# A change to a kernel

A Trainium2 kernel in raw Bass. Each change is traced through the code before it is run; then its result is given, and at the end why.

## The inputs

From the reference program:

~~~python
kernel_name = 'mk_xattn_ffn_d2_seqx_r8_36dc61'
~~~

The reference program's inputs, by name, type and shape:

~~~text
x: float32 [4, 256, 256]
ctx_512: float32 [4, 256, 64]
L0_xattn_Wq: float32 [64, 64]
L0_xattn_Wk: float32 [64, 64]
L0_xattn_gamma_raw: float32 []
L0_ffn_norm1_w: float32 [256]
L0_ffn_norm2_w: float32 [256]
L0_ffn_wq: float32 [256, 2048]
L0_ffn_wk: float32 [256, 512]
L0_ffn_wv: float32 [256, 512]
L0_ffn_wo: float32 [2048, 256]
L0_ffn_gate_w: float32 [256, 8]
L0_ffn_w1: float32 [8, 256, 512]
L0_ffn_w3: float32 [8, 256, 512]
L0_ffn_w2: float32 [8, 512, 256]
L1_ffn_ln1_w: float32 [256]
L1_ffn_wq: float32 [256, 2048]
L1_ffn_wk: float32 [256, 512]
L1_ffn_wv: float32 [256, 512]
L1_ffn_wo: float32 [2048, 256]
L1_ffn_ln2_w: float32 [256]
L1_ffn_gate_w: float32 [256, 8]
L1_ffn_w1: float32 [8, 256, 1024]
L1_ffn_w2: float32 [8, 1024, 256]
L1_ffn_w3: float32 [8, 256, 1024]
~~~

## The kernel

This version passes the check below. Parts that the changes do not touch are left out, as marked.

~~~python
from contextlib import ExitStack
import numpy as np
import concourse.bass as bass
from concourse import mybir
F32 = mybir.dt.float32
I32 = mybir.dt.int32
U32 = mybir.dt.uint32
BF16 = mybir.dt.bfloat16
F32R = mybir.dt.float32r
ALU = mybir.AluOpType
ACT = mybir.ActivationFunctionType
AX_X = mybir.AxisListType.X
P = 128
NB, S, D = 4, 256, 256
CD = 64
NT = NB * S // P
KB = D // P
TS = S // P
EPS = 1e-5
TOPK_SIM = int(S * 0.3)
ROUNDS = -(-TOPK_SIM // 8)
GH, GD = 4, 16
XKV, XG, XD = 8, 4, 8
# ... lines 24 to 26 left out
NE = 8
CF = 256
NSLOT = (2 * NB * S + NE * (P - 1)) // P
EW = KB * 2 * CF + CF // P * D
CHUNK_W = NE * EW
NEG = -1.0e30
QW, KW = 2048, 512
OB = QW // P
WK0, WV0, WO0 = KB * QW, KB * (QW + KW), KB * (QW + 2 * KW)
WA = WO0 + OB * D
# ... lines 37 to 53 stand in the diff
def constants():
    c = np.zeros((P, C_END), np.float32)
    c[:, C_ID:C_ID + P] = np.eye(P)
    c[:, C_TRI:C_TRI + P] = np.triu(np.ones((P, P)), 1)
# ... lines 58 to 70 left out
    c[:, C_THR:C_THR + NT] = P * np.arange(NT)
    c[:, C_TILE:C_TILE + 24] = np.arange(24)
    c[:, C_HALF:C_HALF + 2 * NT] = -0.5
    return c
# ... lines 75 to 243 stand in the diff
                              g[source][:, at, :].rearrange("p o d -> p (o d)"))
class Norm:
    def __init__(self, nc, g, sem, tag, source, mode, weight=None, banks=()):
        self.nc, self.g, self.source, self.mode, self.weight, self.banks = nc, g, source, mode, weight, banks
# ... lines 248 to 252 left out
        self.first = NT + {"ln": 1, "rms": 3, "ln+rms": 4}[mode]
        self.scaled = self.first + {"ln": 1, "rms": 0, "ln+rms": 3}[mode]
        self.end = self.scaled + NT
# ... lines 256 to 260 left out
        qd, con, nc = self.g["qd"], self.g["con"], self.nc
# ... lines 262 to 268 left out
        mv, qd, xn, src = (g[k] for k in ("mv", "qd", "xn", self.source))
# ... lines 270 to 316 left out
                    mm = self.nc.tensor.transpose(self.g["bank"][self.banks[q * KB + k]][:, j * P:(j + 1) * P],
                                                  self.g["xn"][:, 4 * q + j, k * P:(k + 1) * P],
                                                  self.g["con"][:, C_ID:C_ID + P])
                mm.then_inc(self.turned, 1)
    def scalar(self, act):
        for q in range(NT // 4):
            for k in range(KB):
                w = W_N + self.weight * KB + k
                act.wait_ge(self.turned, q * KB + k + 1)
                self.nc.scalar.activation(self.g["yT"][:, k, q * 4 * P:(q + 1) * 4 * P],
                                          self.g["bank"][self.banks[q * KB + k]][:], ACT.Copy,
                                          scale=self.g["sm"][:, w:w + 1]).then_inc(self.in_yt, 1)
    def keep(self, act, free, value):
        if self.mode == "ln+rms":
            qd = self.g["qd"]
            act.wait_ge(self.steps, self.end)
            act.wait_ge(free, value)
            for t in range(NT):
                self.nc.scalar.activation(self.g["y"][:, t, :], self.g[self.source][:, t, :], ACT.Identity,
                                          scale=qd[:, 2, t:t + 1], bias=qd[:, 6, t:t + 1]).then_inc(self.kept, 1)
# ... lines 337 to 362 stand in the diff
        return self.number[job] % 2
    def uses(self, *job):
        return self.number[job] // 2
    def take(self, *job):
        return sorted(self.number[j] for j in self.number if j[0] in "KQ").index(self.number[job])
def split_high(nc, g, act, n, p):
    act.wait_ge(g["wa_loaded"][p], 16 * (n + 1))
    at = slice(PIECES[p], PIECES[p] + PIECE)
    nc.scalar.activation(g["whi"][:, at], g["wraw"][:, at], ACT.Copy).then_inc(g["w_hi"], 1)
def split_low(nc, g, engine, n, p):
# ... lines 373 to 379 stand in the diff
    G = NB * U
    group = lay.heads // lay.kv
# ... lines 382 to 385 left out
    ring = Ring(lay)
# ... lines 387 to 396 left out
    prT = [scratch(f"{tag}_pT{i}", [P, 2, W]) for i in range(2)]
    nmax = [scratch(f"{tag}_nmax{i}", [P, 4]) for i in range(3)]
# ... lines 399 to 404 stand in the diff
    kept = sem(f"{tag}_kept")
    yb_hi = sem(f"{tag}_yb_hi")
    yb_lo = sem(f"{tag}_yb_lo")
    q_full = [sem(f"{tag}_q_full{i}") for i in range(2)]
    q_free = [sem(f"{tag}_q_free{i}") for i in range(2)]
    taken = sem(f"{tag}_taken")
    roped = sem(f"{tag}_roped") if lay.rope else None
    s_mm = sem(f"{tag}_s_mm")
# ... lines 413 to 424 left out
    psQ, psS, psT, psO, psW = [bank[0], bank[7]], bank[1:3], bank[3:5], bank[5], bank[6]
    PIECE_Q, PIECE_O = 3, 5
    CH = 10
    def ready(*job):
        if lay.rope:
# ... lines 430 to 441 stand in the diff
                for k in range(KB):
                    for t in range(TS):
                        mm = nc.tensor.transpose(ps[:, k * S + t * P:k * S + (t + 1) * P], xr[:, t, k * P:(k + 1) * P], ident)
                mm.then_inc(q_full[ring.bank("X", b)], 1)
            def project(job, b, columns, first):
                ps = enter(*job)
                pe.wait_ge(yb_lo, b + 1)
                pe.wait_ge(q_free[ring.bank("X", b)], ring.uses("X", b) + 1)
# ... lines 450 to 460 left out
            def keys(b, n):
                project(("K", b, n), b, 2 * hd, 2 * n * hd)
            def queries(u):
                project(("Q", u), u // U, 2 * hd, 2 * (u % U) * hd)
            def value_rows(b, t):
                ps = enter("V", b, t)
                for k in range(KB):
                    for wp, xp in TERMS:
                        mm = nc.tensor.matmul(ps[:], yb[b % 2][xp][:, k, t * P:(t + 1) * P],
                                              wat[wp][:, WV0 + k * KW:WV0 + (k + 1) * KW],
                                              start=(k == 0 and wp + xp == 0), stop=(k == KB - 1 and wp == 1))
                mm.then_inc(q_full[ring.bank("V", b, t)], 1)
            def scores(u):
                pe.wait_ge(*ready("Q", u))
                for i in range(2):
                    if u >= 1:
                        pe.wait_ge(s_rd, 4 * u - 2 + 2 * i)
                    kv = (2 * (u % U) + i) // group
                    keysT = kT[u // U % 2]
# ... lines 480 to 486 left out
                    mm.then_inc(s_mm, 1)
# ... lines 488 to 517 left out
            def output(u):
# ... lines 519 to 525 left out
                for t in range(TS):
                    for i in range(HB):
                        c = at * HB + i
                        for wp, xp in TERMS:
                            mm = nc.tensor.matmul(psW[:, t * D:(t + 1) * D], oT[u % 3][xp][:, i * S + t * P:i * S + (t + 1) * P],
                                                  wat[wp][:, WO0 + c * D:WO0 + (c + 1) * D],
# ... lines 532 to 537 stand in the diff
            for t in range(TS):
                value_rows(0, t)
# ... lines 540 to 559 stand in the diff
                    values(u - 3)
# ... lines 561 to 563 left out
        def _(act):
            def normalize(b):
                act.wait_ge(chain, CH * (b + 1))
                for t in range(TS):
                    if b >= 1:
                        act.wait_ge(q_full[ring.bank("X", b - 1)], ring.uses("X", b - 1) + 1)
                    nc.scalar.activation(xr[:, t, :], x[:, b * TS + t, :], ACT.Identity, scale=coef[:, 6, t:t + 1],
                                         bias=coef[:, 8, t:t + 1]).then_inc(rows, 1)
                for t in range(TS):
                    nc.scalar.activation(y[:, b * TS + t, :], x[:, b * TS + t, :], ACT.Identity, scale=coef[:, 1, t:t + 1],
                                         bias=coef[:, 7, t:t + 1]).then_inc(kept, 1)
            def features(b):
                act.wait_ge(q_full[ring.bank("X", b)], ring.uses("X", b) + 1)
                if b >= 2:
                    act.wait_ge(q_full[ring.bank("Q", (b - 1) * U - 1)], ring.uses("Q", (b - 1) * U - 1) + 1)
                for k in range(KB):
                    w = W_N + 2 * lay.n * KB + k
                    nc.scalar.activation(yb[b % 2][0][:, k, :], psQ[ring.bank("X", b)][:, k * S:(k + 1) * S], ACT.Copy,
                                         scale=sm[:, w:w + 1]).then_inc(yb_hi, 1)
            def value_rows(b, t):
                j = ring.bank("V", b, t)
                act.wait_ge(q_full[j], ring.uses("V", b, t) + 1)
                if b >= 2 and t == 0:
                    act.wait_ge(o_mm, U * (b - 1))
                nc.scalar.activation(v[b % 2][:, t, :], psQ[j][:], ACT.Copy).then_inc(q_free[j], 1)
# ... lines 589 to 596 left out
            def turned(u):
                for i in range(2):
# ... lines 599 to 601 left out
                    nc.scalar.activation(prT[u % 2][:, i, :], psT[i][:, 0:W], ACT.Copy).then_inc(t_sb, 1)
            def high_output(u):
                act.wait_ge(o_mm, u + 1)
# ... lines 605 to 610 stand in the diff
            normalize(0)
            features(0)
            for t in range(TS):
                value_rows(0, t)
            if lay.n == 1:
# ... lines 616 to 632 stand in the diff
                    high_output(u - 3)
        def dest(job):
            if job[0] == "Q":
# ... lines 636 to 638 left out
        def _(pool):
            half = con[:, C_HALF:C_HALF + TS]
            def coefficients(b):
# ... lines 642 to 664 left out
                nc.gpsimd.tensor_tensor(c[8], c[9], c[6], ALU.mult).then_inc(chain, 1)
            def divide(u):
                pool.wait_ge(inv, u + 1)
                r = rinv[u % 3].rearrange("p (i r) -> p i r", i=2)
                for k, (c0, n, _) in enumerate(PARTS):
                    p = pr[u % 3][:, :, c0:c0 + n]
                    nc.gpsimd.tensor_tensor(p, p, r[:, :, k:k + 1].to_broadcast([P, 2, n]), ALU.mult).then_inc(p_ok, 1)
            def rope(*job):
                if lay.rope:
                    m = ring.take(*job)
# ... lines 675 to 680 stand in the diff
                    split_low(nc, g, nc.gpsimd, 1, p)
            for n in range(KU):
                rope("K", 0, n)
# ... lines 684 to 705 stand in the diff
                j = ring.bank("X", b)
                for k in range(KB):
                    w = W_N + 2 * lay.n * KB + k
                    dve.wait_ge(yb_hi, KB * (b + 1))
                    lo = nc.vector.scalar_tensor_tensor(out=yb[b % 2][1][:, k, :], in0=psQ[j][:, k * S:(k + 1) * S],
                                                        scalar=sm[:, w:w + 1], in1=yb[b % 2][0][:, k, :].bitcast(F32),
                                                        op0=ALU.mult, op1=ALU.subtract)
                    lo.then_inc(q_free[j] if k == KB - 1 else yb_lo, 1)
# ... lines 714 to 758 left out
            def add_output(b):
                dve.wait_ge(kept, TS * (b + 1))
                dve.wait_ge(out_mm, U * (b + 1))
                yt = y[:, b * TS:(b + 1) * TS, :].rearrange("p t d -> p (t d)")
                nc.vector.tensor_tensor(yt, yt, psW[:], ALU.add).then_inc(w_rd, 1)
# ... lines 764 to 770 stand in the diff
            for n in range(KU):
# ... lines 772 to 777 stand in the diff
                    low_output(u - 4)
# ... lines 779 to 782 left out
                if 1 <= u < G + 1:
# ... lines 784 to 797 stand in the diff
    rep = [scratch(f"k_rep{b}", [P, XKV * S]) for b in range(NB)]
    part = [scratch(f"k_part{b}", [P, XKV * S // 2]).bitcast(BF16) for b in range(NB)]
    loaded = [sem(f"k_loaded{b}") for b in range(NB)]
    rounded = sem("k_rounded")
    left = sem("k_left")
    stored = sem("k_stored")
    def fetch(sp):
        for b in range(NB):
            sp.dma_start(rep[b], g["ctx_rep_in"][b]).then_inc(loaded[b], 16)
# ... lines 807 to 811 left out
    def scalar(act, first, end):
        for n in range(first, end):
# ... lines 814 to 817 left out
            nc.scalar.activation(part[b], rep[b], ACT.Copy).then_inc(rounded, 1)
    def vector(dve, first, end):
        for n in range(first, end):
            b = n % NB
            mask = con[:, C_M1:C_M1 + 1] if n < NB else con[:, C_M2:C_M2 + 1]
            dve.wait_ge(loaded[b], 16)
            dve.wait_ge(rounded, n + 1)
            if n >= NB:
                dve.wait_ge(left, b + 1)
            nc.vector.scalar_tensor_tensor(out=rep[b] if n < NB else part[b], in0=part[b], scalar=mask, in1=rep[b],
# ... lines 828 to 833 stand in the diff
    best = scratch(f"{tag}_best", [P, NT, 8])
# ... lines 835 to 838 left out
    before = scratch(f"{tag}_before", [P, NT + 1, NE])
# ... lines 840 to 842 left out
    end = scratch(f"{tag}_end", [P, NE])
# ... lines 844 to 860 left out
    norm = Norm(nc, g, sem, f"m{lay.n}", "y", "rms", 2 * lay.n + 1, banks=(2, 3, 4, 5))
# ... lines 862 to 865 left out
        def _(sp):
            if lay.n == 0:
                fetch_keys(sp)
            sp.dma_start(g["ring"][:, 0:CHUNK_W], g["wm_in"][lay.n][0]).then_inc(g["ring_loaded"][lay.n], 16)
            if lay.n == 0:
                store_keys(sp)
# ... lines 872 to 939 left out
        def _(act):
            norm.scalar(act)
            if lay.n == 0:
                round_keys(act, 0, 3)
            act.wait_ge(step, BEFORE["gap"])
            nc.scalar.activation(wgt[:, 2, :], gap, ACT.Exp).then_inc(exp_ok, 1)
            if lay.n == 0:
                round_keys(act, 3, 2 * NB)
# ... lines 948 to 966 left out
        def _(pool):
            norm.pool(pool)
            pool.wait_ge(norm.steps, norm.end)
            for k in range(2):
                pool.wait_ge(slot_ok, k + 1)
                for t in range(NT):
                    nc.gpsimd.indirect_dma_start(
                        g["xs_dram"][lay.n], bass.IndirectOffsetOnAxis(ap=slot[k][:, t:t + 1], axis=0),
                        xn[:, t, :], None).then_inc(sent, 16)
            pool.wait_ge(sent, 2 * NT * 16)
def expert_phase(nc, g, sem, scratch, lay):
    con, sm, bank, ring, offs = (g[k] for k in ("con", "sm", "bank", "ring", "offs"))
    tag, NS, C = f"e{lay.n}", lay.steps, lay.chunks
    ident = con[:, C_ID:C_ID + P]
# ... lines 981 to 1005 left out
    stored = sem(f"{tag}_stored")
    loaded = g["ring_loaded"][lay.n]
# ... lines 1008 to 1026 left out
        def _(pool):
            pool.wait_ge(turned, KB * len(GROUPS))
            nc.gpsimd.memset(acc, 0.0).then_inc(cleared, 1)
# ... lines 1030 to 1098 left out
            def take(s, par):
                act.wait_ge(hidt_mm, s + 1)
                if not isinstance(s, int) or s >= 2:
                    act.wait_ge(dn_mm, s - 1)
                nc.scalar.activation(hidT[par].rearrange("p k t -> p (k t)"), psT[par][:, 0:CF], ACT.Copy).then_inc(hidt_sb, 1)
# ... lines 1104 to 1155 left out
def combine_phase(nc, g, sem, scratch, lay):
# ... lines 1157 to 1160 left out
    add = sem(f"{tag}_add")
    stored = sem(f"{tag}_stored")
    with nc.Block() as block:
        @block.gpsimd
        def _(pool):
            for t in range(NT):
                for k in range(2):
                    nc.gpsimd.indirect_dma_start(
                        rows[k][:, t, :], None, g["ys_dram"][lay.n],
                        bass.IndirectOffsetOnAxis(ap=slot[k][:, t:t + 1], axis=0)).then_inc(got[k][t // 2], 16)
        @block.vector
        def _(dve):
# ... lines 1173 to 1175 left out
            for q in range(NT // 2):
# ... lines 1177 to 1183 left out
                if lay.n == 0:
                    for t in (2 * q, 2 * q + 1):
                        dve.wait_ge(add, n - 1 + t % 2)
                        tile_stats(nc, g, "x", t)
        if lay.n == 1:
            @block.sync
            def _(sp):
                for q in range(NT // 2):
                    sp.wait_ge(add, NT + 4 * (q + 1))
# ... lines 1193 to 1198 stand in the diff
    pT = [scratch(f"x_pT{i}", [P, TS, 2, 2 * S]) for i in range(4)]
    xq = scratch("x_xq", [P, NT * XKV * W2 // 2]).bitcast(BF16).rearrange("p (t h c) -> p t h c", t=NT, c=XR)
    high = scratch("x_high", [P, NT * D // 2]).bitcast(BF16).rearrange("p (t d) -> p t d", t=NT)
# ... lines 1202 to 1205 left out
    add = [scratch(f"x_add{i}", [P, 8 * TS, XD]) for i in range(2)]
# ... lines 1207 to 1209 left out
    ident = scratch("x_ident", [P, P], BF16)
# ... lines 1211 to 1213 left out
    loaded = sem("x_loaded")
# ... lines 1215 to 1221 left out
    s_mm = sem("x_s_mm")
# ... lines 1223 to 1230 left out
    psS, psP, psT, psO, psU = bank[0:2], bank[2:4], bank[4], bank[5], bank[6]
    psT = psT[:].bitcast(BF16)
    UNITS = NB * XKV
    norm = Norm(nc, g, sem, "nx", "x", "ln")
# ... lines 1235 to 1475 left out
def program(nc, x_in, ctx_t, ctx_tok, ctx_rep, wqk, small, const, wa0, wa1, wm0, wm1, out):
    ctx = ExitStack()
    with ctx:
        def sb(name, shape, dt=F32):
            return ctx.enter_context(nc.sbuf_tensor(name, shape, dt))
        def sem(name):
            return ctx.enter_context(nc.semaphore(name))
        g = {
# ... lines 1484 to 1493 stand in the diff
            "qd": sb("qd", [P, 8, NT]),
            "slot": [sb(f"slot{k}", [P, NT], U32) for k in range(2)],
            "wgt": sb("wgt", [P, 3, NT]),
# ... lines 1497 to 1499 left out
            "xs_dram": [nc.dram_tensor(f"xs{n}", (NSLOT * P, D), F32, kind="Internal").ap() for n in range(2)],
            "ys_dram": [nc.dram_tensor(f"ys{n}", (NSLOT * P, D), F32, kind="Internal").ap() for n in range(2)],
            "keys_dram": nc.dram_tensor("keys", (NB, P, XKV, S), BF16, kind="Internal").ap(),
            "wa_loaded": [sem(f"wa_loaded{p}") for p in range(len(PIECES))],
# ... lines 1504 to 1508 left out
        def phase(f, *args, give_back=False):
            with ExitStack() as own:
# ... lines 1511 to 1514 left out
                f(nc, g, own_sem if give_back else sem,
                  lambda name, shape, dt=F32: own.enter_context(nc.sbuf_tensor(name, shape, dt))[:], *args)
# ... lines 1517 to 1519 left out
                        def _(pool):
                            for s in sems:
                                pool.sem_clear(s)
        for n, lay in enumerate(LAYERS):
            with ExitStack() as shared:
                base = -(-nc.sbuf_base // 32) * 32
                g["wlo"] = shared.enter_context(nc.sbuf_tensor(f"wlo{n}", [P, WA], F32R))[:]
                g["wraw"] = nc.alloc_sbuf_tensor_at(f"wraw{n}", [P, WA], F32, offset=base)[:]
# ... lines 1528 to 1536 stand in the diff
                phase(expert_phase, lay)
            phase(combine_phase, lay)
def kernel(**inputs):
# ... lines 1540 to 1555 left out
    ctx_t = ctx2.T
# ... lines 1557 to 1566 left out
        "x_in": tiles(inputs["x"].reshape(NB * S, D)), "ctx_t": ctx_t, "ctx_tok": tiles(ctx2), "ctx_rep": rep,
# ... lines 1568 to 1572 left out
    for name, a in data.items():
        arrays[name] = np.ascontiguousarray(a)
        args.append(nc.dram_tensor(name, a.shape, F32, kind="ExternalInput").ap())
# ... lines 1576 to 1579 left out
~~~

## The check

Each version is built for the chip and then run in the instruction-level simulator with its race detector on. The run must end, and the outputs must be finite and agree with the reference within bounds. A version can fail by a data race, a semaphore race, a deadlock, NaN or inf, wrong values, a read of memory that it has not written, or a refusal by the build. The simulator fills memory that was never written with NaN and refuses most reads of bytes that still belong to an earlier tile. The race detector takes semaphore waits and drains, with what follows from them, as order. Queue order serves between TensorE's matmuls and transposes, except in the row-tile case below; on another engine it does not order a compute instruction's write after an earlier compute instruction's read, whatever the distance. It also counts as data races, when nothing orders them, two engines on one PSUM bank and 32-partition quadrant, reads included; two matmuls from different row tiles of one tiling mode into one bank and quadrant; and two Pool instructions in which different Q7 cores both read or both write the same 16 partitions, the cores being counted from each operand's start partition. A wait on an engine's compute instruction covers its earlier compute instructions. Most reads of SBUF or PSUM bytes last written under another tensor's name are refused, padding included.

## Change 1, to the kernel above

~~~diff
--- before.py
+++ after.py
@@ -37,17 +37,17 @@
 PIECE = KB * 2 * KW
 PIECES = (WK0, 0, PIECE, WO0, WO0 + PIECE)
 class Layer:
-    def __init__(self, n, heads, kv, f, rope, act, x_at, k_at, v_at):
+    def __init__(self, n, heads, kv, f, rope, act, a_at, m_at, x_at, k_at, v_at):
         self.n, self.heads, self.kv, self.rope, self.act = n, heads, kv, rope, act
-        self.x_at, self.k_at, self.v_at = x_at, k_at, v_at
+        self.a_at, self.m_at, self.x_at, self.k_at, self.v_at = a_at, m_at, x_at, k_at, v_at
         self.hd = QW // heads
         self.units = heads // 2
         self.kunits = kv // 2
         self.scale = float(1.0 / np.sqrt(self.hd))
         self.chunks = f // CF
         self.steps = self.chunks * NSLOT
-LAYERS = [Layer(0, 16, 4, 512, True, ACT.Silu, 2, (3, 4), (5, 6)),
-          Layer(1, 32, 8, 1024, False, ACT.Relu, 5, (7, 8, 9, 10), (11, 12))]
+LAYERS = [Layer(0, 16, 4, 512, True, ACT.Silu, 3, 3, 5, (6, 9), (7, 8)),
+          Layer(1, 32, 8, 1024, False, ACT.Relu, None, 3, 5, (7, 8, 9, 10), (11, 12))]
 C_ID, C_TRI, C_ONE, C_MASK, C_COS, C_SIN = 0, 128, 256, 384, 640, 896
 C_GM, C_IOTA, C_THR, C_TILE, C_HALF, C_M1, C_M2, C_END = 1152, 1156, 1164, 1172, 1196, 1212, 1213, 1214
 W_N, W_G, W_GAM, W_END = 0, 8, 40, 41
@@ -75,169 +75,6 @@
 def load_pieces(sp, g, layer):
     for p, at in enumerate(PIECES):
         sp.dma_start(g["wraw"][:, at:at + PIECE], g["wa_in"][layer][:, at:at + PIECE]).then_inc(g["wa_loaded"][p], 16)
-def graph_phase(nc, g, sem, scratch):
-    x, con, sm, mv, qd, bank = g["x"], g["con"], g["sm"], g["mv"], g["qd"], g["bank"]
-    ident = con[:, C_ID:C_ID + P]
-    qk = scratch("g_qk", [CD, 2 * S])
-    sim = [[scratch(f"g_sim{i}_{u}", [P, S]) for u in range(TS)] for i in range(2)]
-    sig = [[scratch(f"g_sig{i}_{u}", [P, S]) for u in range(TS)] for i in range(2)]
-    left = [scratch(f"g_left{u}", [P, S]) for u in range(TS)]
-    top = [scratch(f"g_top{u}", [P, ROUNDS, 8]) for u in range(TS)]
-    stat = scratch("g_stat", [P, NT, 6])
-    gam = scratch("g_gam", [P, 3])
-    norm = scratch("g_norm", [P, TS, D])
-    ctx_t = scratch("g_ctxT", [CD, NB * S])
-    wqk = scratch("g_wqk", [CD, 2 * CD])
-    loaded = sem("g_loaded")
-    x_in = sem("g_x_in")
-    zeroed = sem("g_zeroed")
-    stored = sem("g_stored")
-    gate = sem("g_gate")
-    stats = sem("g_stats")
-    rstd = sem("g_rstd")
-    q_mm = sem("g_q_mm")
-    q_sb = sem("g_q_sb")
-    s_mm = sem("g_s_mm")
-    s_sb = sem("g_s_sb")
-    pick = sem("g_pick")
-    a_t = sem("g_a_t")
-    mix = sem("g_mix")
-    psS = [bank[1:3], bank[4:6]]
-    QK = TS * (2 * ROUNDS - 1) + TS
-    MX = 2 * TS + 2
-    with nc.Block() as block:
-        @block.sync
-        def _(sp):
-            sp.dma_start(wqk[:], g["wqk_in"]).then_inc(loaded, 16)
-            sp.dma_start(ctx_t[:], g["ctx_t_in"]).then_inc(loaded, 16)
-            sp.dma_start(con[:], g["const_in"]).then_inc(loaded, 16)
-            sp.dma_start(sm[:], g["small_in"]).then_inc(x_in, 16)
-            sp.dma_start(x[:], g["x_in"]).then_inc(x_in, 16)
-            load_pieces(sp, g, 0)
-            sp.wait_ge(zeroed, 1)
-            for n in range(2):
-                sp.dma_start(g["xs_dram"][n].rearrange("(t p) d -> p t d", p=P),
-                             g["zero"][:].rearrange("p (o d) -> p o d", o=1).to_broadcast([P, NSLOT, D])
-                             ).then_inc(stored, 16)
-            sp.wait_ge(stored, 32)
-        @block.gpsimd
-        def _(pool):
-            nc.gpsimd.memset(g["zero"][:], 0.0).then_inc(zeroed, 1)
-            pool.wait_ge(loaded, 48)
-            pool.wait_ge(stats, 2 * NT + 1)
-            nc.gpsimd.tensor_tensor(qd[:, 1, :], qd[:, 0, :], con[:, C_HALF:C_HALF + NT], ALU.pow).then_inc(rstd, 1)
-            for p in range(len(PIECES)):
-                split_low(nc, g, nc.gpsimd, 0, p)
-        @block.tensor
-        def _(pe):
-            pe.wait_ge(loaded, 48)
-            def similarities(b):
-                pe.wait_ge(q_sb, 2 * b)
-                nc.tensor.matmul(bank[0][:, 0:S], wqk[:], ctx_t[:, b * S:(b + 1) * S],
-                                 start=True, stop=True).then_inc(q_mm, 1)
-                pe.wait_ge(q_sb, 2 * b + 2)
-                if b >= 2:
-                    pe.wait_ge(s_sb, (b - 1) * 2 * TS)
-                for u in range(TS):
-                    nc.tensor.matmul(psS[b % 2][u][:, 0:S], qk[:, u * P:(u + 1) * P], qk[:, S:2 * S],
-                                     start=True, stop=True).then_inc(s_mm, 1)
-            similarities(0)
-            for b in range(NB):
-                if b + 1 < NB:
-                    similarities(b + 1)
-                pe.wait_ge(pick, (b + 1) * QK)
-                pe.wait_ge(mix, b * MX)
-                for u in range(TS):
-                    for v in range(TS):
-                        mm = nc.tensor.transpose(bank[3][:, v * S + u * P:v * S + (u + 1) * P],
-                                                 left[u][:, v * P:(v + 1) * P], ident)
-                mm.then_inc(a_t, 1)
-        @block.scalar
-        def _(act):
-            scale = float(1.0 / (np.sqrt(GD) * GH))
-            for b in range(NB):
-                act.wait_ge(q_mm, b + 1)
-                act.wait_ge(s_mm, b * TS)
-                for i in range(2):
-                    nc.scalar.activation(qk[:, i * S:(i + 1) * S], bank[0][i * CD:(i + 1) * CD, 0:S],
-                                         ACT.Copy).then_inc(q_sb, 1)
-                for u in range(TS):
-                    act.wait_ge(s_mm, b * TS + u + 1)
-                    if b >= 2:
-                        act.wait_ge(pick, (b - 1) * QK)
-                    nc.scalar.activation(sim[b % 2][u][:], psS[b % 2][u][:, 0:S], ACT.Copy, scale=scale).then_inc(s_sb, 1)
-                    nc.scalar.activation(sig[b % 2][u][:], psS[b % 2][u][:, 0:S], ACT.Sigmoid, scale=scale).then_inc(s_sb, 1)
-                if b == 0:
-                    act.wait_ge(x_in, 32)
-                    nc.scalar.activation(gam[:, 0:1], sm[:, W_GAM:W_GAM + 1], ACT.Sigmoid).then_inc(gate, 1)
-                if b == 1:
-                    for p in range(len(PIECES)):
-                        split_high(nc, g, act, 0, p)
-        @block.vector
-        def _(dve):
-            def normalizers():
-                dve.wait_ge(x_in, 32)
-                for t in range(NT):
-                    nc.vector.bn_stats(stat[:, t, :], x[:, t, :]).then_inc(stats, 1)
-                for t in range(NT):
-                    dve.wait_ge(stats, t + 1)
-                    nc.vector.bn_aggr(mv[:, t, :], stat[:, t, :]).then_inc(stats, 1)
-                dve.wait_ge(stats, 2 * NT)
-                nc.vector.tensor_scalar(qd[:, 0, :], mv[:, :, 1], EPS, None, ALU.add).then_inc(stats, 1)
-                dve.wait_ge(gate, 1)
-                nc.vector.tensor_scalar(gam[:, 1:2], gam[:, 0:1], -1.0, 1.0, ALU.mult, ALU.add).then_inc(stats, 1)
-                nc.vector.tensor_scalar(gam[:, 2:3], gam[:, 0:1], 0.5, None, ALU.mult).then_inc(stats, 1)
-                dve.wait_ge(rstd, 1)
-                dve.wait_ge(stats, 2 * NT + 3)
-                nc.vector.tensor_scalar(qd[:, 2, :], qd[:, 1, :], gam[:, 1:2], None, ALU.mult).then_inc(stats, 1)
-                dve.wait_ge(stats, 2 * NT + 4)
-                nc.vector.scalar_tensor_tensor(out=qd[:, 3, :], in0=mv[:, :, 0], scalar=-1.0, in1=qd[:, 2, :],
-                                               op0=ALU.mult, op1=ALU.mult).then_inc(stats, 1)
-                dve.wait_ge(stats, 2 * NT + 5)
-            for b in range(NB):
-                n = 0
-                dve.wait_ge(s_sb, (b + 1) * (2 * TS))
-                dve.wait_ge(a_t, b)
-                for r in range(ROUNDS):
-                    for u in range(TS):
-                        dve.wait_ge(pick, b * QK + max(n - 1, 0))
-                        nc.vector.max(top[u][:, r, :], (sim[b % 2] if r == 0 else left)[u][:]).then_inc(pick, 1)
-                        n += 1
-                    for u in range(TS):
-                        if r < ROUNDS - 1:
-                            dve.wait_ge(pick, b * QK + n - 1)
-                            nc.vector.match_replace(left[u][:], top[u][:, r, :], (sim[b % 2] if r == 0 else left)[u][:],
-                                                    NEG).then_inc(pick, 1)
-                            n += 1
-                last = (TOPK_SIM - 1) % 8
-                for u in range(TS):
-                    dve.wait_ge(pick, b * QK + n - 1)
-                    nc.vector.scalar_tensor_tensor(out=left[u][:], in0=sim[b % 2][u][:], scalar=top[u][:, ROUNDS - 1, last:last + 1],
-                                                   in1=sig[b % 2][u][:], op0=ALU.is_ge, op1=ALU.mult).then_inc(pick, 1)
-                    n += 1
-                assert n == QK
-                if b == 0:
-                    normalizers()
-                for u in range(TS):
-                    dve.wait_ge(mix, b * MX)
-                    nc.vector.tensor_scalar(norm[:, u, :], x[:, b * TS + u, :],
-                                            qd[:, 2, b * TS + u:b * TS + u + 1], qd[:, 3, b * TS + u:b * TS + u + 1],
-                                            ALU.mult, ALU.add).then_inc(mix, 1)
-                dve.wait_ge(a_t, b + 1)
-                dve.wait_ge(mix, b * MX + TS)
-                pair = norm[:].rearrange("p t d -> p (t d)")
-                nc.vector.scalar_tensor_tensor(out=pair, in0=bank[3][:], scalar=gam[:, 2:3], in1=pair,
-                                               op0=ALU.mult, op1=ALU.add).then_inc(mix, 1)
-                dve.wait_ge(mix, b * MX + TS + 1)
-                for u in range(TS):
-                    nc.vector.scalar_tensor_tensor(out=norm[:, u, :], in0=left[u][:], scalar=gam[:, 2:3],
-                                                   in1=norm[:, u, :], op0=ALU.mult, op1=ALU.add).then_inc(mix, 1)
-                dve.wait_ge(mix, b * MX + 2 * TS + 1)
-                xb = x[:, b * TS:(b + 1) * TS, :].rearrange("p t d -> p (t d)")
-                nc.vector.tensor_tensor(xb, xb, pair, ALU.add).then_inc(mix, 1)
-                dve.wait_ge(mix, (b + 1) * MX)
-                for u in range(TS):
-                    tile_stats(nc, g, "x", b * TS + u)
 def tile_stats(nc, g, source, tile):
     at = slice(tile, tile + 1) if isinstance(tile, int) else bass.ds(tile, 1)
     return nc.vector.bn_stats(g["stat"][:, at, :].rearrange("p o s -> p (o s)"),
@@ -337,26 +174,24 @@
 class Ring:
     def __init__(self, lay):
         self.number = {}
-        for u in range(-2, NB * lay.units):
-            if u == -2:
-                self.batch(lay, 0, None)
+        for t in range(-1, NB * lay.units):
+            if 0 <= t and t + 2 < NB * lay.units:
+                self.place("Q", t + 2)
+            for c in range(NB):
+                at = t - (c - 1) * lay.units
+                if lay.a_at is not None and (t == -1 if c == 0 else at == lay.a_at):
+                    self.place("A", c)
+                if t == -1 if c == 0 else at == lay.x_at:
+                    self.place("X", c)
+                for n in range(lay.kunits):
+                    if t == -1 if c == 0 else at == lay.k_at[n]:
+                        self.place("K", c, n)
+                for n in range(TS):
+                    if t == -1 if c == 0 else at == lay.v_at[n]:
+                        self.place("V", c, n)
+            if t == -1:
                 self.place("Q", 0)
                 self.place("Q", 1)
-            elif u >= 0:
-                if u + 2 < NB * lay.units:
-                    self.place("Q", u + 2)
-                b, at = divmod(u, lay.units)
-                if b + 1 < NB:
-                    self.batch(lay, b + 1, at)
-    def batch(self, lay, b, at):
-        if at in (None, lay.x_at):
-            self.place("X", b)
-        for n in range(lay.kunits):
-            if at in (None, lay.k_at[n]):
-                self.place("K", b, n)
-        for t in range(TS):
-            if at in (None, lay.v_at[t]):
-                self.place("V", b, t)
     def place(self, *job):
         self.number[job] = len(self.number)
     def bank(self, *job):
@@ -373,7 +208,7 @@
     engine.wait_ge(g["w_hi"], n * len(PIECES) + p + 1)
     at = slice(PIECES[p], PIECES[p] + PIECE)
     engine.tensor_tensor(g["wlo"][:, at], g["wraw"][:, at], g["whi"][:, at].bitcast(F32), ALU.subtract).then_inc(g["w_lo"][p], 1)
-def attention_phase(nc, g, sem, scratch, lay):
+def front_phase(nc, g, sem, scratch, lay):
     x, y, con, sm, bank, mv = (g[k] for k in ("x", "y", "con", "sm", "bank", "mv"))
     ident = con[:, C_ID:C_ID + P]
     tag, hd, U, KU = f"a{lay.n}", lay.hd, lay.units, lay.kunits
@@ -399,6 +234,37 @@
     total = [scratch(f"{tag}_sum{i}", [P, 4]) for i in range(3)]
     rinv = [scratch(f"{tag}_rinv{i}", [P, 4]) for i in range(3)]
     idle = scratch(f"{tag}_idle", [P, 1])
+    if lay.n == 0:
+        gam = scratch("g_gam", [P, 3])
+        gstat = scratch("g_stat", [P, NT, 6])
+        gmv = scratch("g_mv", [P, NT, 2])
+        gq = scratch("g_q", [P, 5, NT])
+        sim = scratch("g_sim", [P, NB, TS * S])
+        sig = scratch("g_sig", [P, NB, TS * S])
+        left = [scratch(f"g_left{i}", [P, TS * S]) for i in range(2)]
+        top = scratch("g_top", [P, TS, ROUNDS, 8])
+        xg = scratch("g_xg", [P, TS * D])
+        ctx_t = scratch("g_ctxT", [CD, NB * S])
+        wqk = scratch("g_wqk", [CD, 2 * CD])
+        qk = scratch("g_qk", [CD, 2, NB * S])
+        loaded = sem("g_loaded")
+        con_in = sem("g_con_in")
+        x_in = sem("g_x_in")
+        zeroed = sem("g_zeroed")
+        stored = sem("g_stored")
+        gate = sem("g_gate")
+        stats = sem("g_stats")
+        rstd = sem("g_rstd")
+        qk_mm = sem("g_qk_mm")
+        qk_sb = sem("g_qk_sb")
+        sim_mm = sem("g_sim_mm")
+        sim_sb = sem("g_sim_sb")
+        sig_sb = sem("g_sig_sb")
+        pick = sem("g_pick")
+        blended = sem("g_blended")
+        mixed = sem("g_mixed")
+    PICKS, EARLY = 2 * TS * ROUNDS, 6
+    MIX = 1 + TS
     means = sem(f"{tag}_means")
     chain = sem(f"{tag}_chain")
     rows = sem(f"{tag}_rows")
@@ -430,12 +296,46 @@
             return roped, ring.take(*job) + 1
         return q_free[ring.bank(*job)], ring.uses(*job) + 1
     with nc.Block() as block:
+        if lay.n == 0:
+            @block.sync
+            def _(sp):
+                sp.dma_start(wqk, g["wqk_in"]).then_inc(loaded, 16)
+                sp.dma_start(ctx_t, g["ctx_t_in"]).then_inc(loaded, 16)
+                sp.dma_start(sm[:], g["small_in"]).then_inc(x_in, 16)
+                sp.dma_start(x[:], g["x_in"]).then_inc(x_in, 16)
+                sp.dma_start(con[:], g["const_in"]).then_inc(con_in, 16)
+                load_pieces(sp, g, 0)
+                sp.wait_ge(zeroed, 1)
+                for n in range(2):
+                    sp.dma_start(g["xs_dram"][n].rearrange("(t p) d -> p t d", p=P),
+                                 g["zero"][:].rearrange("p (o d) -> p o d", o=1).to_broadcast([P, NSLOT, D])
+                                 ).then_inc(stored, 16)
+                sp.wait_ge(stored, 32)
         @block.tensor
         def _(pe):
             def enter(*job):
                 if ring.uses(*job):
                     pe.wait_ge(q_free[ring.bank(*job)], ring.uses(*job))
                 return psQ[ring.bank(*job)]
+            def similarities():
+                pe.wait_ge(loaded, 32)
+                for h in range(2):
+                    nc.tensor.matmul(psQ[h][:], wqk, ctx_t[:, h * 2 * S:(h + 1) * 2 * S], start=True, stop=True).then_inc(qk_mm, 1)
+                for b in range(NB):
+                    pe.wait_ge(qk_sb, 2 * (b // 2 + 1))
+                    for t in range(TS):
+                        mm = nc.tensor.matmul(bank[1 + b][:, t * S:(t + 1) * S], qk[:, 0, b * S + t * P:b * S + (t + 1) * P],
+                                              qk[:, 1, b * S:(b + 1) * S], start=True, stop=True)
+                    mm.then_inc(sim_mm, 1)
+                pe.wait_ge(con_in, 16)
+            def turn_graph(b):
+                ps = enter("A", b)
+                pe.wait_ge(pick, PICKS * (b + 1))
+                for t in range(TS):
+                    for k in range(TS):
+                        mm = nc.tensor.transpose(ps[:, k * S + t * P:k * S + (t + 1) * P],
+                                                 left[b % 2][:, t * S + k * P:t * S + (k + 1) * P], ident)
+                mm.then_inc(q_full[ring.bank("A", b)], 1)
             def turn_rows(b):
                 ps = enter("X", b)
                 pe.wait_ge(rows, TS * (b + 1))
@@ -532,6 +432,10 @@
                                                   start=(c == 0 and t == 0 and wp + xp == 0),
                                                   stop=(c == OB - 1 and wp == 1), skip_group_check=True)
                 mm.then_inc(out_mm, 1)
+            if lay.n == 0:
+                similarities()
+                turn_graph(0)
+                pe.wait_ge(sig_sb, NB)
             turn_rows(0)
             for n in range(KU):
                 keys(0, n)
@@ -540,20 +444,22 @@
             queries(0)
             queries(1)
             for u in range(G + 4):
-                b, at = divmod(u, U)
                 if u < G:
                     scores(u)
                 if u + 2 < G:
                     queries(u + 2)
-                if b + 1 < NB:
+                for c in range(1, NB):
+                    at = u - (c - 1) * U
+                    if at == lay.a_at:
+                        turn_graph(c)
                     if at == lay.x_at:
-                        turn_rows(b + 1)
+                        turn_rows(c)
                     for n in range(KU):
                         if at == lay.k_at[n]:
-                            keys(b + 1, n)
+                            keys(c, n)
                     for t in range(TS):
                         if at == lay.v_at[t]:
-                            value_rows(b + 1, t)
+                            value_rows(c, t)
                 if 2 <= u < G + 2:
                     turn(u - 2)
                 if 3 <= u < G + 3:
@@ -605,6 +511,35 @@
                 if u >= 3:
                     act.wait_ge(out_mm, u - 2)
                 nc.scalar.activation(oT[u % 3][0][:], psO[:, 0:HB * S], ACT.Copy).then_inc(o_sb, 1)
+            def graph_start():
+                scale = float(1.0 / (np.sqrt(GD) * GH))
+                for h in range(2):
+                    act.wait_ge(qk_mm, h + 1)
+                    for i in range(2):
+                        nc.scalar.activation(qk[:, i, h * 2 * S:(h + 1) * 2 * S], psQ[h][i * CD:(i + 1) * CD, :],
+                                             ACT.Copy).then_inc(qk_sb, 1)
+                for b in range(NB):
+                    act.wait_ge(sim_mm, b + 1)
+                    nc.scalar.activation(sim[:, b, :], bank[1 + b][:], ACT.Copy, scale=scale).then_inc(sim_sb, 1)
+                for b in range(NB):
+                    nc.scalar.activation(sig[:, b, :], bank[1 + b][:], ACT.Sigmoid, scale=scale).then_inc(sig_sb, 1)
+                act.wait_ge(x_in, 32)
+                nc.scalar.activation(gam[:, 0:1], sm[:, W_GAM:W_GAM + 1], ACT.Sigmoid).then_inc(gate, 1)
+            def blend(b):
+                act.wait_ge(stats, 2 * NT + 6)
+                if b >= 1:
+                    act.wait_ge(mixed, MIX * (b - 1) + 2)
+                for t in range(TS):
+                    n = b * TS + t
+                    nc.scalar.activation(xg[:, t * D:(t + 1) * D], x[:, n, :], ACT.Identity, scale=gq[:, 4, n:n + 1],
+                                         bias=gq[:, 3, n:n + 1]).then_inc(blended, 1)
+            if lay.n == 0:
+                graph_start()
+                for p in range(PIECE_Q):
+                    split_high(nc, g, act, 0, p)
+                blend(0)
+                for p in range(PIECE_Q, PIECE_O):
+                    split_high(nc, g, act, 0, p)
             if lay.n == 1:
                 for p in range(PIECE_Q):
                     split_high(nc, g, act, 1, p)
@@ -616,17 +551,19 @@
                 for p in range(PIECE_Q, PIECE_O):
                     split_high(nc, g, act, 1, p)
             for u in range(G + 3):
-                b, at = divmod(u, U)
                 if u < G:
                     exponents(u)
-                if b + 1 < NB:
+                for c in range(1, NB):
+                    at = u - (c - 1) * U
+                    if lay.n == 0 and at == lay.a_at - 1:
+                        blend(c)
                     if at == lay.x_at - 1:
-                        normalize(b + 1)
+                        normalize(c)
                     if at == lay.x_at:
-                        features(b + 1)
+                        features(c)
                     for t in range(TS):
                         if at == lay.v_at[t]:
-                            value_rows(b + 1, t)
+                            value_rows(c, t)
                 if 2 <= u < G + 2:
                     turned(u - 2)
                 if u >= 3:
@@ -675,6 +612,13 @@
                     pool.wait_ge(taken, 2 * (m + 1))
                     pool.wait_ge(q_free[ring.bank(*job)], ring.uses(*job) + 1)
                     nc.gpsimd.tensor_tensor(dest(job), dest(job), rot[m % 2], ALU.add).then_inc(roped, 1)
+            if lay.n == 0:
+                nc.gpsimd.memset(g["zero"][:], 0.0).then_inc(zeroed, 1)
+                pool.wait_ge(con_in, 16)
+                pool.wait_ge(stats, 2 * NT + 1)
+                nc.gpsimd.tensor_tensor(gq[:, 1, :], gq[:, 0, :], con[:, C_HALF:C_HALF + NT], ALU.pow).then_inc(rstd, 1)
+                for p in range(PIECE_Q):
+                    split_low(nc, g, nc.gpsimd, 0, p)
             coefficients(0)
             if lay.n == 1:
                 for p in range(1, PIECE_O):
@@ -684,22 +628,94 @@
             rope("Q", 0)
             rope("Q", 1)
             for u in range(G + 1):
-                b, at = divmod(u, U)
                 if u >= 1:
                     divide(u - 1)
                 if u + 2 < G:
                     rope("Q", u + 2)
-                if b + 1 < NB:
-                    if at == lay.x_at - 2:
-                        coefficients(b + 1)
+                if lay.n == 0 and u in (1, 2):
+                    split_low(nc, g, nc.gpsimd, 0, PIECE_Q + u - 1)
+                for c in range(1, NB):
+                    at = u - (c - 1) * U
+                    if at == lay.m_at:
+                        coefficients(c)
                     for n in range(KU):
                         if at == lay.k_at[n]:
-                            rope("K", b + 1, n)
+                            rope("K", c, n)
         @block.vector
         def _(dve):
             cos = con[:, C_COS:C_COS + S].rearrange("p (o s) -> p o s", o=1)
             sin = con[:, C_SIN:C_SIN + S].rearrange("p (o s) -> p o s", o=1)
+            def row_stats():
+                dve.wait_ge(x_in, 32)
+                for t in range(NT):
+                    nc.vector.bn_stats(gstat[:, t, :], x[:, t, :]).then_inc(stats, 1)
+                for t in range(NT):
+                    dve.wait_ge(stats, t + 1)
+                    nc.vector.bn_aggr(gmv[:, t, :], gstat[:, t, :]).then_inc(stats, 1)
+                dve.wait_ge(stats, 2 * NT)
+                nc.vector.tensor_scalar(gq[:, 0, :], gmv[:, :, 1], EPS, None, ALU.add).then_inc(stats, 1)
+            def row_scales():
+                dve.wait_ge(gate, 1)
+                nc.vector.tensor_scalar(gam[:, 1:2], gam[:, 0:1], -1.0, 1.0, ALU.mult, ALU.add).then_inc(stats, 1)
+                nc.vector.tensor_scalar(gam[:, 2:3], gam[:, 0:1], 0.5, None, ALU.mult).then_inc(stats, 1)
+                dve.wait_ge(rstd, 1)
+                dve.wait_ge(stats, 2 * NT + 3)
+                nc.vector.tensor_scalar(gq[:, 2, :], gq[:, 1, :], gam[:, 1:2], None, ALU.mult).then_inc(stats, 1)
+                dve.wait_ge(stats, 2 * NT + 4)
+                nc.vector.scalar_tensor_tensor(out=gq[:, 3, :], in0=gmv[:, :, 0], scalar=-1.0, in1=gq[:, 2, :],
+                                               op0=ALU.mult, op1=ALU.mult).then_inc(stats, 1)
+                nc.vector.tensor_scalar(gq[:, 4, :], gq[:, 2, :], 1.0, None, ALU.add).then_inc(stats, 1)
+            def rounds(b, first, end):
+                for r in range(first, end):
+                    source = sim[:, b, :] if r == 0 else left[b % 2]
+                    n = b * PICKS + 2 * TS * r
+                    if r == 0:
+                        dve.wait_ge(sim_sb, b + 1)
+                    for t in range(TS):
+                        if n + t >= 2:
+                            dve.wait_ge(pick, n + t - 1)
+                        nc.vector.max(top[:, t, r, :], source[:, t * S:(t + 1) * S]).then_inc(pick, 1)
+                    if r == ROUNDS - 1:
+                        return
+                    for t in range(TS):
+                        dve.wait_ge(pick, n + TS + t - 1)
+                        nc.vector.match_replace(left[b % 2][:, t * S:(t + 1) * S], top[:, t, r, :], source[:, t * S:(t + 1) * S],
+                                                NEG).then_inc(pick, 1)
+            def threshold(b):
+                last = (TOPK_SIM - 1) % 8
+                n = b * PICKS + 2 * TS * ROUNDS - TS
+                dve.wait_ge(sig_sb, b + 1)
+                for t in range(TS):
+                    dve.wait_ge(pick, n + t - 1)
+                    at = slice(t * S, (t + 1) * S)
+                    nc.vector.scalar_tensor_tensor(out=left[b % 2][:, at], in0=sim[:, b, at],
+                                                   scalar=top[:, t, ROUNDS - 1, last:last + 1], in1=sig[:, b, at],
+                                                   op0=ALU.is_ge, op1=ALU.mult).then_inc(pick, 1)
+            def mix(b):
+                j = ring.bank("A", b)
+                dve.wait_ge(q_full[j], ring.uses("A", b) + 1)
+                dve.wait_ge(blended, TS * (b + 1))
+                xb = x[:, b * TS:(b + 1) * TS, :].rearrange("p t d -> p (t d)")
+                nc.vector.scalar_tensor_tensor(out=xg, in0=psQ[j][:], scalar=gam[:, 2:3], in1=xg,
+                                               op0=ALU.mult, op1=ALU.add).then_inc(q_free[j], 1)
+                dve.wait_ge(q_free[j], ring.uses("A", b) + 1)
+                nc.vector.scalar_tensor_tensor(out=xb, in0=left[b % 2], scalar=gam[:, 2:3], in1=xg,
+                                               op0=ALU.mult, op1=ALU.add).then_inc(mixed, 1)
+                dve.wait_ge(mixed, MIX * b + 1)
+                for t in range(TS):
+                    tile_stats(nc, g, "x", b * TS + t).then_inc(mixed, 1)
+            def graph_rounds(u):
+                for c in range(1, NB):
+                    at = u - (c - 1) * U
+                    if c == 1 and at in (0, 1):
+                        rounds(1, EARLY + 2 * at, EARLY + 2 * (at + 1))
+                    if c > 1 and -6 <= at < 2:
+                        rounds(c, (at + 6) * ROUNDS // 8, (at + 7) * ROUNDS // 8)
+                    if at == lay.a_at - 1:
+                        threshold(c)
             def moments(b):
+                if lay.n == 0:
+                    dve.wait_ge(mixed, MIX * (b + 1))
                 for t in range(TS):
                     nc.vector.bn_aggr(mv[:, b * TS + t, :], g["stat"][:, b * TS + t, :]).then_inc(means, 1)
             def features(b):
@@ -764,7 +780,17 @@
                 dve.wait_ge(w_rd, b + 1)
                 for t in range(TS):
                     tile_stats(nc, g, "y", b * TS + t)
+            if lay.n == 0:
+                row_stats()
+                rounds(0, 0, 2)
+                row_scales()
+                rounds(0, 2, ROUNDS)
+                threshold(0)
+                rounds(1, 0, 1)
+                mix(0)
             moments(0)
+            if lay.n == 0:
+                rounds(1, 1, 4)
             if lay.n == 1:
                 split_low(nc, g, nc.vector, 1, 0)
             features(0)
@@ -772,6 +798,8 @@
                 take("K", 0, n)
             take("Q", 0)
             take("Q", 1)
+            if lay.n == 0:
+                rounds(1, 4, EARLY)
             for u in range(G + 4):
                 b, at = divmod(u, U)
                 if u >= 4:
@@ -784,14 +812,19 @@
                     invert(u - 1)
                 if u + 2 < G:
                     take("Q", u + 2)
-                if b + 1 < NB:
-                    if at == lay.x_at - 2:
-                        moments(b + 1)
+                for c in range(1, NB):
+                    at = u - (c - 1) * U
+                    if at == lay.a_at:
+                        mix(c)
+                    if at == lay.m_at:
+                        moments(c)
                     if at == lay.x_at:
-                        features(b + 1)
+                        features(c)
                     for n in range(KU):
                         if at == lay.k_at[n]:
-                            take("K", b + 1, n)
+                            take("K", c, n)
+                if lay.n == 0:
+                    graph_rounds(u)
             add_output(NB - 1)
 def key_rows(nc, g, sem, scratch):
     con = g["con"]
@@ -828,6 +861,8 @@
                                            op0=ALU.mult, op1=ALU.add).then_inc(left, 1)
     return fetch, store, scalar, vector
 def route_phase(nc, g, sem, scratch, lay):
+    g["yT"] = scratch(f"r{lay.n}_yT", [P, KB, NT * P])
+    g["xn"] = scratch(f"r{lay.n}_xn", [P, NT, D])
     con, sm, bank, yT, xn, slot, wgt, offs = (g[k] for k in ("con", "sm", "bank", "yT", "xn", "slot", "wgt", "offs"))
     tag = f"r{lay.n}"
     logit = scratch(f"{tag}_logit", [P, NT, NE])
@@ -1193,6 +1228,7 @@
                     sp.dma_start(g["out"][:, 2 * q:2 * q + 2, :], x[:, 2 * q:2 * q + 2, :]).then_inc(stored, 16)
                 sp.wait_ge(stored, 16 * (NT // 2))
 def cross_phase(nc, g, sem, scratch):
+    g["xn"] = scratch("x_xn", [P, NT, D])
     con, bank, x, xn, keys = (g[k] for k in ("con", "bank", "x", "xn", "keys_dram"))
     PAIRS = XKV // 2
     W2 = XG * XR
@@ -1484,10 +1520,8 @@
             "bank": [ctx.enter_context(nc.psum_tensor(f"bank{i}", [P, 512], F32)) for i in range(8)],
             "x": sb("x", [P, NT, D]),
             "y": sb("y", [P, NT, D]),
-            "yT": sb("yT", [P, KB, NT * P]),
             "con": sb("con", [P, C_END]),
             "sm": sb("sm", [P, W_END]),
-            "xn": sb("xn", [P, NT, D]),
             "zero": sb("zero", [P, D]),
             "stat": sb("stat", [P, NT, 6]),
             "mv": sb("mv", [P, NT, 2]),
@@ -1528,9 +1562,7 @@
                 if n == 1:
                     phase(cross_phase)
                 g["whi"] = shared.enter_context(nc.sbuf_tensor(f"whi{n}", [P, WA], F32R))[:]
-                if n == 0:
-                    phase(graph_phase)
-                phase(attention_phase, lay, give_back=(n == 0))
+                phase(front_phase, lay, give_back=(n == 0))
             with ExitStack() as shared:
                 g["ring"] = shared.enter_context(nc.sbuf_tensor(f"ring{n}", [P, 2 * CHUNK_W], F32))
                 phase(route_phase, lay)
~~~

### Trace

1. Hunks in order.
 - `Layer` gains `a_at`, `m_at`; layer 0 becomes a_at 3, m_at 3, x_at 5, k_at (6, 9), v_at (7, 8).
 - `graph_phase` goes.
 - `Ring.number` is rebuilt with "A" jobs on `psQ` (banks 0 and 7).
 - `front_phase` gets graph scratch (`sim`, `sig`, `left`, `top`, `xg`, `qk`, `gq`) and semaphores.
 - A sync block is added.
 - PE gets `similarities`, `turn_graph` and new trips.
 - ACT gets `graph_start`, `blend`.
 - Pool gets rstd and low splits.
 - DVE gets `rounds`, `threshold`, `mix`, `graph_rounds`.
 - `yT`, `xn` become scratch in route; `xn` also in cross.
 - The phase call changes.

2. Ring order against PE order. t=-1 numbers A0=0, X0=1, K00=2, K01=3, V00=4, V01=5, Q0=6, Q1=7. PE issues `turn_graph(0)`, `turn_rows(0)`, keys, value rows, queries: equal. In trip u both place Q(u+2), then per c: A, X, K, V. The conditional expression parses as `(t == -1) if c == 0 else at == ...`. The last job besides Q is K(3,1) at u=25, inside 0..31. Layer 1 guards `a_at` None in Ring; `at == None` never holds elsewhere, and ACT tests `lay.n == 0 and` first.

3. Opening PSUM. `qk_mm` goes into banks 0 and 7; ACT's four copies raise `qk_sb` to 4, and b=2 waits `2 * (b // 2 + 1)` = 4. So A0 into bank 0 and X0 into bank 7, both with uses 0 and no `enter` wait, follow those reads. Batch b's similarities go to bank 1+b (1..4). Could `scores(0)` or a transpose meet the sigmoid reads there? `pe.wait_ge(sig_sb, NB)` precedes `turn_rows(0)`, and A0 uses only bank 0. Two `start=True` matmuls per bank are single-shot, so cleared bits lose nothing.

4. Removed block's waits. `loaded` 48 covered con. PE now waits `con_in` before the transposes, Pool before C_HALF. DVE's cos/sin reads follow `mix(0)`, whose `q_full` comes from PE after `con_in`. ACT's `sm` and `x` reads follow `x_in` 32. SP still drains `stored`.

5. `pick` counts. ROUNDS = ceil(76/8) = 10, PICKS = 40: 20 max, 18 match_replace, 2 threshold = 40. For b=0, r=1: n=4, max t=0 waits 3, so op index 2 (its match_replace) is done. Match_replace t waits n+t+1, covering the max at index n+t. Threshold t=0 at index 38 waits 37, covering max index 36.

6. The counts need batches never interleaved. Prologue: rounds(0,..), threshold(0), rounds(1) 0-1, 1-4, 4-6. Trips 0,1: 6-8, 8-10. Trip 2: c=1 threshold(1) first, then c=2, at=-6, round 0-1. For at -6..1 the ends are 1,2,3,5,6,7,8,10. Trip 10: threshold(2), then c=3 starts. Trip 18: threshold(3). Sequential throughout.

7. `left[b % 2]` reuse. Batch 2 first writes left[0] in trip 2. Its last readers are PE A0 (closed by `q_full` in mix(0)) and mix(0)'s second op (closed by `dve.wait_ge(mixed, MIX * b + 1)`). Batch 3 writes left[1] in trip 10; mix(1) ran at trip 3 with the same waits. PE reads after `pick` 40(b+1).

8. `stats`: 8 + 8 + 1 = 17 for Pool's pow; gam ops 19; gq2 20; gq3 21; gq4 22, and `blend` waits 2*NT+6 = 22. gq4 = 1 + scale, so blend yields x + normalized x; mix adds both gated terms, the same sum as the old code. Transpose layout `k*S + t*P` from `t*S + k*P` matches the old bank[3] one.

9. `xg` and `x`. mixed gets 1 + 2 = MIX 3 per batch. blend(1) waits 2, past the final reader of xg at count 1. mix(b) waits `blended` 2(b+1) before overwriting x, and row_stats' x reads were waited at `stats`. mix's second op waits its own `q_free[j]` increment; could another increment meet it early? The next job on j must enter on that same value, so no. `moments` waits 3(b+1).

10. Deadlock hunt, prologue. mix(0) needs A0 (pick 40, already issued) and blend(0). blend(0) needs stats 22, which needs gate (ACT, before the splits) and rstd (Pool, after 17). ACT's splits need only DMAs. Pool's low splits 0-2 need w_hi 3, issued before blend. No cycle.

11. Trip 3, c=1. PE: scores(3), Q5, A1, whose bank was Q4's, taken in DVE trip 2. pick 80 comes in DVE trip 2; blend(1) in ACT trip 2. DVE: Q5, mix(1), moments(1); Pool coefficients(1) in trip 3; normalize in 4; X1 in 5; Q8 and K10 in 6 after features in 5.

12. k_at 9 falls after batch 1 scoring starts at u=8. Is K(1,1) needed then? group=4; kv reaches 2 at u%U=4, u=12. Lines 480 to 486, which may hold the key wait, are left out. Batch b's features rewrite yb at trip 8b-3 after Q((b-1)U-1); K(b-2,1) was issued in the prologue for b=2 and at trip 9 for b=3, earlier on PE, so that wait covers it. V(1,1) lands in trip 8, first used by values(8) in trip 11. ACT's v overwrite waits `o_mm` U(b-1).

13. Weight pieces. Layer 0 now splits inside the phase: low pieces 0-2 before coefficients, 3-4 at Pool trips 1 and 2. PE's waits on `w_lo` sit in left-out lines 450 to 460 and 519 to 525. Layer 1 already split within this phase, but whether those waits are generic cannot be read here. Pool trips 1,2 depend on inv 1 and 2, on the ropes' `taken` and `q_free` and on the splits' `w_hi`, not on output, so no cycle.

14. Memory. Graph scratch is about 8192+8192+4096+640+2048+4096+512+8192, near 36 KiB; yT and xn return 16384. Net growth is near 20 KiB. The hidden scratch prevents a total. Route's yT and xn are written there by its Norm, and `sent` drains before the phase ends. Cross writes x_xn before reading it; its "ln" Norm has no weight.

15. Names and semaphores. DVE keeps `b, at`; the inner loop overwrites `at` only after `take("Q", u + 2)`, and no later use of the outer `at` is printed. Given-back semaphores: every DMA one (`loaded`, `x_in`, `con_in`, `stored`) is waited to its full value before the block ends.

16. Forecast: no fault follows from the printed lines. The riskiest new access is match_replace into `left[0]` for batch 2 in trip 2, closed by mix(0)'s waits on `q_full` and `mixed`. Residual risk lies in space and in the unseen key and weight waits.

Verdict before the run: it passes the check (chance of passing: 74 in 100).

### Result

The version failed with a data race.

~~~text
RaceCondition: Single-core race (core 0)
READ(a0_kT1) without proper synchronization with prior op WRITE(a0_kT1) which is Pool instruction #56, but this READ is only synchronized with Pool instructions through #55.
Prior Instruction I-2663 :  PL TensorTensor wait:S[a0_q_free1]>=9 out=[dt.float32@a0_kT1_set:[[1024, 128], [1, 512]]] in=[dt.float32@a0_kT1_set:[[1024, 128], [1, 512]], dt.float32@a0_rot1_set:[[512, 128], [1, 512]]] op=AluOpType.add  update:S[a0_roped]++1
Current Instruction I-528 :  PE Matmult wait:S[a0_s_rd]>=30 out=[dt.float32@bank1_set:[[512, 128], [1, 128]]] in=[dt.float32@a0_kT1_set:[[1024, 128], [1, 128]], dt.float32@a0_qT2_set:[[512, 128], [1, 128]]] start_tensor_calc=True stop_tensor_calc=True tile_size=(128, 128) tile_position=(0, 0) 
~~~

## Trying a fix

The waiting `a0_s_rd` count 30 is `4 * u - 2 + 2 * i` at u=8, i=0: the first scores of batch 1. The writer's `a0_q_free1` count 9 means uses 8 on ring bank 1, job 17. In trip 6 the ring places Q(8)=16 and then K(1,0)=17, so Pool ropes the key after the query. `ready("Q", 8)` asks for `roped` 11, while K(1,0)'s addition brings 12. The change set this off with `k_at` (6, 9): at (3, 4) every key preceded Q(8). Step 12 weighed only K(1,1), which Q(12) follows. K(2,0) and K(3,0) slip likewise behind Q(16) and Q(24). `scores` must wait for its own key job; that covers every batch and keeps the new schedule.

~~~diff
--- before.py
+++ after.py
@@ -373,4 +373,6 @@
             def scores(u):
                 pe.wait_ge(*ready("Q", u))
+                if lay.rope:
+                    pe.wait_ge(*ready("K", u // U, (2 * (u % U)) // group // 2))
                 for i in range(2):
                     if u >= 1:
~~~

With group 4, both heads of a unit share one key job, so one wait per call serves both. At u=8 it asks for `roped` 12, which K(1,0)'s addition supplies. That job is issued on PE in trip 6 and roped by Pool in trip 6, so trip 8 closes no cycle. The other waits ask for counts already covered by Q. Layer 1 is untouched. Later trips, and the scratch moved into route and cross, remain the risk. Chance of passing: 77 in 100.

The patched version passed the check.

The pass bears out the cause and the `roped` wait; the patched version was not run on a chip. It cures the fault and gives up nothing of the change.

The forecast's "The other waits ask for counts already covered by Q" is false. At u=16 and u=24 the key's count is also one above Q's: 22 against 21, and 32 against 31. These waits are needed too, though no run tested them alone.

## Why change 1 failed

The deciding rule, from the message and the Trainium skill's "Trainium Architecture — The Big Picture", is that engines run independently and only semaphores order them. Before the change, both key units were roped ahead of the batch's first query, so the query's count covered them.

A chip has the same hazard: the matmul could read keys before the rotation is added. Two trips of slack guarantee nothing. Neither version was run on a chip.

The trace in hindsight. Step 12 went wrong. It asked "Is K(1,1) needed then?" and left the matter to lines not printed. It never asked about K(1,0), which u = 8 needs.

Step 11 set down "Q8 and K10 in 6" without noticing which of the two comes first on Pool, or that the printed query wait in `scores(8)` covers only the first. The lines to compare were `pe.wait_ge(*ready("Q", u))`, `return roped, ring.take(*job) + 1`, and the Pool loop with the query rope ahead of the key rope. Setting the old `k_at` beside the new one around trip 6 would have exposed an order that the schedule alone had supplied.

Step 16's forecast fell with this. Its riskiest access was the wrong one, though it did leave some risk to the unseen key waits. The ring numbering of step 2, the `pick` counts of step 5 and the `mixed` counts of step 9 recount correctly.

To carry over. When a change moves a producer in a schedule and several jobs share one counting semaphore, renumber the increments and check each consumer's wait value against every operand it reads, not only the one the wait names.
